# A change to a kernel

A Trainium2 kernel in raw Bass. Each change is traced through the code before it is run; then its result is given, and at the end why.

## The inputs

From the reference program:

~~~python
kernel_name = 'mk_flamingo_gated_d4_seqx_r8_1bf298'
~~~

The reference program's inputs, by name, type and shape:

~~~text
x: float32 [1, 1024, 128]
ctx_1024: float32 [1, 6404, 128]
mask_Bx1xS2_bf1: bool [1, 1, 6404]
g_xattn: float32 [4]
g_ffn: float32 [4]
L0_xattn_Wq: float32 [128, 128]
L0_xattn_bq: float32 [128]
L0_xattn_Wk: float32 [128, 128]
L0_xattn_bk: float32 [128]
L0_xattn_Wv: float32 [128, 128]
L0_xattn_bv: float32 [128]
L0_xattn_Wo: float32 [128, 128]
L0_xattn_bo: float32 [128]
L0_ffn_q_node_w: float32 [15, 128]
L0_ffn_q_node_b: float32 [15]
L0_ffn_q_w1: float32 [16, 128, 64]
L0_ffn_q_b1: float32 [16, 64]
L0_ffn_q_w2: float32 [16, 64, 128]
L0_ffn_q_b2: float32 [16, 128]
L0_ffn_k_node_w: float32 [15, 128]
L0_ffn_k_node_b: float32 [15]
L0_ffn_k_w1: float32 [16, 128, 64]
L0_ffn_k_b1: float32 [16, 64]
L0_ffn_k_w2: float32 [16, 64, 128]
L0_ffn_k_b2: float32 [16, 128]
L0_ffn_v_node_w: float32 [15, 128]
L0_ffn_v_node_b: float32 [15]
L0_ffn_v_w1: float32 [16, 128, 64]
L0_ffn_v_b1: float32 [16, 64]
L0_ffn_v_w2: float32 [16, 64, 128]
L0_ffn_v_b2: float32 [16, 128]
L1_xattn_Wq: float32 [128, 128]
L1_xattn_Wkv: float32 [128, 256]
L1_xattn_Wout: float32 [128, 128]
L1_xattn_bout: float32 [128]
L1_ffn_router_w: float32 [128, 14]
L1_ffn_rms_w: float32 [14, 128]
L1_ffn_w1: float32 [14, 128, 256]
L1_ffn_w2: float32 [14, 256, 128]
L1_ffn_rms_w_s: float32 [2, 128]
L1_ffn_w1_s: float32 [2, 128, 256]
L1_ffn_w2_s: float32 [2, 256, 128]
L2_xattn_Wq: float32 [128, 128]
L2_xattn_bq: float32 [128]
L2_xattn_Wk: float32 [128, 128]
L2_xattn_bk: float32 [128]
L2_xattn_Wv: float32 [128, 128]
L2_xattn_bv: float32 [128]
L2_xattn_ln_gamma: float32 [128]
L2_xattn_ln_beta: float32 [128]
L2_ffn_Wg: float32 [8, 128, 512]
L2_ffn_Wu: float32 [8, 128, 512]
L2_ffn_Wd: float32 [8, 512, 128]
L3_xattn_Wq: float32 [128, 128]
L3_xattn_bq: float32 [128]
L3_xattn_Wk: float32 [128, 128]
L3_xattn_bk: float32 [128]
L3_xattn_Wv: float32 [128, 128]
L3_xattn_bv: float32 [128]
L3_xattn_Wo: float32 [128, 128]
L3_xattn_bo: float32 [128]
L3_ffn_w_router: float32 [128, 8]
L3_ffn_wi: float32 [8, 128, 512]
L3_ffn_wo: float32 [8, 512, 128]
~~~

## The kernel

This version passes the check below. Parts that the changes do not touch are left out, as marked.

~~~python
from contextlib import ExitStack
import concourse.bass as bass
from concourse import mybir
F32 = mybir.dt.float32
BF16 = mybir.dt.bfloat16
F32R = mybir.dt.float32r
I32 = mybir.dt.int32
U8 = mybir.dt.uint8
ALU = mybir.AluOpType
ACT = mybir.ActivationFunctionType
X_AXIS = mybir.AxisListType.X
P = 128
S = 1024
D = 128
NT = S // P
CTX = 6404
H = 16
HD = D // H
NC = -(-CTX // P)
LAST = CTX - (NC - 1) * P
TC = 3
# ... lines 22 to 27 stand in the diff
PIECES = PARTS * HD
PROD = PARTS * PIECES
SROWS = PROD + 1 + PARTS
HALF = P // 2
T8 = H // 2
SCALE = float(HD) ** -0.5
# ... lines 34 to 36 left out
VC = HD + 1
ATT = ("L0", "L1", "L3")
NSW = 4
# ... lines 40 to 43 left out
        self.eng, self.sem, self.n = eng, sem, 0
    def __call__(self, ins):
        ins.then_inc(self.sem, 1)
        self.n = self.n + 1
        self.eng.wait_ge(self.sem, self.n)
# ... lines 49 to 62 stand in the diff
        for _qh in range(2):
            _nx = (NT // 2) * (_qh + 1) if ATT[_a] == "L1" else 0
            SWEEPS.append(Sweep(len(SWEEPS), _a, _hh, _qh, _nx, SWEEPS))
def flamingo_decoder(nc, t, out, ks, v_scr, q_scr, m_scr, row_scr):
    with ExitStack() as ctx:
        def sb(name, shape, dt=F32):
            return ctx.enter_context(nc.sbuf_tensor(name, shape, dt))
        def sem(name):
            return ctx.enter_context(nc.semaphore(name))
# ... lines 72 to 77 stand in the diff
        head_of = sb("head_of", [P, 32], BF16)
        stair = sb("stair", [P, P], BF16)
        upper = sb("upper", [P, P], BF16)
        ones_row = sb("ones_row", [1, P])
        zero_one = sb("zero_one", [P, 2, P])
# ... lines 83 to 90 left out
        wo = sb("wo", [P, 3, D])
# ... lines 92 to 105 left out
        kparts = sb("kparts", [P, PARTS, TC, 3, P], F32R)
        gram = sb("gram", [P, D + 1])
        sum_bk = sb("sum_bk", [P, D])
# ... lines 109 to 114 stand in the diff
        mask_f = sb("mask_f", [64, P])
        mask_fill = sb("mask_fill", [64, 2, P])
# ... lines 117 to 127 left out
        with nc.sbuf_tensor("q_parts", [P, PARTS, S], F32R) as q_parts:
            pass
        accs = sb("accs", [P, 4, S])
# ... lines 131 to 134 left out
        bound_row = sb("bound_row", [1, H])
        bound_max = sb("bound_max", [1, 1])
        flag = sb("flag", [1, 3], I32)
        with nc.sbuf_tensor("wide", [P, H, S], BF16) as wide:
# ... lines 139 to 147 stand in the diff
        kparts2 = [kparts[:, :, :, :, :], spare[:, 0:at_v].bitcast(F32R).rearrange("p (s c a k) -> p s c a k", s=PARTS, c=TC, a=3)]
        v_next2 = [v_next[:, :, :, :, :], spare[:, at_v:at_v + TC * 2 * H * VC].rearrange("p (c a h v) -> p c a h v", c=TC, a=2, h=H)]
        at_c = [TC * (D + 1) * i for i in range(UNROLL)]
        c_in = [c_in0[:, :, :]] + [spare2[:, o:o + TC * (D + 1)].rearrange("p (c d) -> p c d", c=TC) for o in at_c[:-1]]
        c_T = [c_T0[:, :], spare2[:, at_c[-1]:at_c[-1] + TW]]
        rden = sb("rden", [P, NT, H])
# ... lines 154 to 161 stand in the diff
        w_in = sem("w_in")
        wv_in = sem("wv_in")
        b_in = sem("b_in")
        w_late = sem("w_late")
        rows_in = sem("rows_in")
        rows_ready = sem("rows_ready")
        rows_out = sem("rows_out")
# ... lines 169 to 186 left out
        v_final = sem("v_final")
# ... lines 188 to 202 left out
        qn_ps = sem("qn_ps")
        bound_ready = sem("bound_ready")
# ... lines 205 to 211 stand in the diff
        acc_ev = sem("acc_ev")
# ... lines 213 to 217 left out
        mx_in = [sem(f"mx_in{a}") for a in range(3)]
# ... lines 219 to 223 left out
        mx_out = [sem(f"mx_out{a}") for a in range(3)]
# ... lines 225 to 228 left out
        def by_head(ap):
# ... lines 230 to 235 stand in the diff
            return qs[:, T8 // 2 * (u // 8) + u % 4, 512 * i:512 * i + 512]
        def norm_stats(chain, src):
            v = nc.vector
            for n in range(NT):
                last = v.bn_stats(ln_st[:, n, :], src[:, n, :])
# ... lines 241 to 245 left out
        def norm(dve, chain, src, dst, j, done=None, stats=True):
# ... lines 247 to 278 left out
        NODES, LEAVES, DEPTH = 15, 16, 4
        HC = LEAVES * 64 // P
# ... lines 281 to 284 left out
        probs_flat = probs[:, :, :, :].rearrange("p i e n -> p (i e n)")
# ... lines 286 to 289 left out
        B1_AT, RMS_AT = 3 * NODES, 3 * NODES + 3 * HC
# ... lines 291 to 299 stand in the diff
        qkv = [accs[:, n, :] for n in range(3)]
        v_tok = accs[:, 3, :]
        prob_q = [probs_flat[:, S * i:S * i + S] for i in range(2)]
        prob_T = [probs_flat[:, S * (2 + i):S * (3 + i)] for i in range(2)]
# ... lines 304 to 307 left out
        E1, E1S, HID1 = 14, 2, 256
        E2, E3, HID3, CAP = 8, 8, 512, 64
        rw1 = sb("rw1", [P, E1])
        rw3 = sb("rw3", [P, E3])
# ... lines 312 to 322 stand in the diff
        l2bq = sb("l2bq", [P, 1])
        gamma_b = sb("gamma_b", [P, 2, D])
        moe_acc = kf[:, :]
        moe_hid = [probs_flat, accs_flat]
# ... lines 327 to 404 left out
        def moe_sp(sp, m, parts, then=None):
# ... lines 406 to 458 left out
        def const_pool(g, chain):
# ... lines 460 to 465 left out
                         allow_small_or_imprecise_dtypes=True))
# ... lines 467 to 473 stand in the diff
        def between_pool(pool, a):
            if a == 1:
                m = MOE[0]
                pool.wait_ge(f_cols, 1)
                def scale(e, i, loads):
                    pool.wait_ge(e_in[i], loads)
                    nc.gpsimd.tensor_tensor(eA[i][:, 0:HID1], eA[i][:, 0:HID1],
                                             cols_w[:, bass.ds(e + RMS_AT, 1)].to_broadcast([P, HID1]), ALU.mult).then_inc(e_scaled, 1)
# ... lines 482 to 488 left out
                nc.gpsimd.tensor_tensor(flat, flat, mask_T[:, 0:NC].unsqueeze(2).to_broadcast([P, NC, H * VC]), ALU.mult).then_inc(v_final, 1)
        def moe_pe(pe, m, hT):
            te = nc.tensor
            def up(e, i, loads, first=False):
                pe.wait_ge(e_in[i], loads)
                if m.scaled:
                    pe.wait_ge(e_scaled, e + 1)
                for k in range(m.units):
                    c, half = divmod(k, 2)
# ... lines 498 to 506 left out
            def down(e, i, loads, first=False):
# ... lines 508 to 514 left out
                for n in range(NT):
                    for c in range(m.chunks):
                        last = te.matmul(PS[:, 6 + n // 4, n % 4 * P:n % 4 * P + P], moe_hid[i][:, S * c + P * n:S * c + P * n + P],
                                         eC[i][:, P * c:P * c + P], start=(c == 0 and (m.gated or (first and n % 4 == 0))), stop=True,
                                         skip_group_check=True)
# ... lines 520 to 545 left out
        def moe_dve(dve, m):
            v = nc.vector
            def mul(e, i):
                if not m.up:
                    return
                for k in range(m.units):
                    c, half = divmod(k, 2)
# ... lines 553 to 585 left out
        def router_dve(dve, chain, n_e, i):
# ... lines 587 to 599 left out
            for s, src in ((s1, pr), (s2, lg)):
# ... lines 601 to 605 left out
                if s is s1:
# ... lines 607 to 612 stand in the diff
            chain(v.tensor_tensor(b3, ps, node_b[:, :].unsqueeze(1).to_broadcast([P, NT, 3 * NODES]), ALU.add))
            chain(v.tensor_scalar(b3, b3, 0.0, None, ALU.is_ge))
            for l in range(DEPTH):
                w = 2 ** l
                dst = leaf[:, :, 0:LEAVES] if l == DEPTH - 1 else paths[l + 1][:, :, :]
                dst = dst.rearrange("p m (w s) -> p m w s", s=2)
# ... lines 619 to 653 left out
        def fff_act(act):
            sc = nc.scalar
# ... lines 656 to 659 left out
            for u in range(3 * 2 * HC):
# ... lines 661 to 664 left out
                col = B1_AT + HC * net + k // 2
# ... lines 666 to 829 left out
        def between_pe(pe, a):
# ... lines 831 to 856 left out
            if a == 2:
# ... lines 858 to 863 left out
                te.matmul(c2, ones[:, :], egate[:, :, 0:E3], start=True, stop=False)
                te.matmul(c2, tri[:, :], egate[:, :, E3:2 * E3], start=False, stop=True).then_inc(r_cum, 1)
                moe_pe(pe, MOE[2], xT)
        def xk_part(i, c):
# ... lines 868 to 874 stand in the diff
        MAX_OUT = 16 * (PARTS + 2) + KEYS_IN
        USES = [(NTILE + 1) // 2, NTILE // 2]
        STORES = 16 * PARTS * 2
# ... lines 878 to 886 left out
        def _(sp):
            ctx_rows = t["ctx_1024"][0]
            def load_ctx(j, off, n=TC):
                sp.dma_start(c_in[off % UNROLL][:, 0:n, 0:D],
                             ctx_rows[bass.ds(at(j, off, TW, 0), n * P), :].rearrange("(c p) d -> p c d", p=P)).then_inc(c_loaded[off % UNROLL], 16)
# ... lines 892 to 900 left out
            def k_step(j, off, ahead=TC):
                b = off % 2
                for c, done in enumerate((k_act, k_low)):
                    sp.wait_ge(done, at(j, off, 3, 3))
                    for e in range(2):
                        sp.dma_start(key_scr[bass.ds(at(j, off, TC, 0), TC), :, e, c].rearrange("c a d t k -> (d t) (c a) k"),
                                     kparts2[b][HALF * e:HALF * e + HALF, c].bitcast(F32).rearrange("p c a k -> p (c a) k")).then_inc(k_out[b], 16)
# ... lines 908 to 920 left out
            for a in range(3):
                def load_keys(b, c, hh, done):
                    for e in range(2):
                        parts = key_scr[bass.ds(c, 1), a, e, :, :, hh * (T8 // 2):(hh + 1) * (T8 // 2), :].rearrange("c s d t k -> (c s d) (t k)")
                        sp.dma_start(kr[b][HALF * e:HALF * e + PROD, :, :].bitcast(F32).rearrange("r t k -> r (t k)"),
# ... lines 926 to 936 stand in the diff
                        sp.wait_ge(k_low, 3 * NTILE + i + 1)
                        for c in range(PARTS):
# ... lines 939 to 961 stand in the diff
                    sp.wait_ge(mx_out[a], 16 * PARTS)
# ... lines 963 to 969 stand in the diff
                    if s.w % NSW == 0 and ATT[a] == "L1":
# ... lines 971 to 989 stand in the diff
                between_sp(sp, a, load_values)
# ... lines 991 to 994 left out
        def _(pool):
# ... lines 996 to 1028 left out
            g.memset(zero_one[:, 1, :], 1.0)
            chain(g.memset(valid[:, :], 1.0))
            chain(g.affine_select(out=valid[:, :], in_=valid[:, :], compare_op=ALU.is_ge, fill=0.0,
                                  base=CTX - 1, pattern=[[-1, P]], channel_multiplier=-P))
# ... lines 1033 to 1039 stand in the diff
                chain(g.memset(one_row[HALF * e + PROD:HALF * e + PROD + 1, :], 1.0))
            for c in range(PARTS):
                for r in range(PARTS):
                    at_r = PIECES * c + HD * r
                    dst = pick[:, c].rearrange("p t (e x) -> p t e x", e=2)[:, :, :, at_r:at_r + HD]
# ... lines 1045 to 1053 left out
            for a in range(3):
                pool.wait_ge(v_final, a + 1)
                if ATT[a] == "L1":
                    pool.wait_ge(xv_ready, 1)
# ... lines 1058 to 1075 stand in the diff
            sc = nc.scalar
            chain = Chain(act, act_c)
            for a in (0, 2):
                for i, n in ((1, "bk"), (0, "bq")):
                    src = t[f"{ATT[a]}_xattn_{n}"].rearrange("(t e d o) -> e d t o", t=T8, e=2, o=1)
                    for e in range(2):
                        act.dma_start(bqk[HALF * e:HALF * e + HALF, i, a:a + 1], src[e], allow_slow_non_contiguous=True).then_inc(b_in, 16)
            for i, n in ((0, "L0_xattn_bv"), (2, "L3_xattn_bv"), (3, "L2_xattn_bk"), (4, "L2_xattn_bv")):
                act.dma_start(b5[:, i, :], t[n].partition_broadcast(P)).then_inc(b_in, 16)
            def k_step(j, off, first=False, last=False):
                b = off % 2
                buffer_out(act, k_out, STORES, j, off)
                for a in range(3):
# ... lines 1089 to 1093 left out
                    sc.activation(ksq[:, a, :], PS[:, 1 + a, 0:TW], ACT.Square, bias=bqk[:, 1, a:a + 1]).then_inc(k_act, 1)
                    if a == 0 and not last:
                        rows(j, off + 1, first)
            def rows(j, off, first=False):
# ... lines 1098 to 1100 left out
                sc.activation(c_T[off % 2], PS[:, 0, 0:TW], ACT.Copy).then_inc(ct_ready, 1)
# ... lines 1102 to 1108 left out
            act.dma_start(mask_u8[NC - 1:NC, 0:LAST], mask[(NC - 1) * P:CTX].unsqueeze(0)).then_inc(rows_in, 16)
            act.dma_start(c_last[0:LAST, 0:D], t["ctx_1024"][0][(NC - 1) * P:CTX, :]).then_inc(rows_in, 16)
            act.dma_start(x[:, :, :], t["x"][0].rearrange("(n p) d -> p n d", p=P)).then_inc(x_in, 16)
# ... lines 1112 to 1118 stand in the diff
                for i, n in enumerate(("g_xattn", "g_ffn")):
                    act.dma_start(gates_raw[:, 4 * i:4 * i + 4], t[n].partition_broadcast(P)).then_inc(w_late, 16)
            def constant_rows():
# ... lines 1122 to 1127 stand in the diff
                for i in range(2):
                    act.dma_start(rows_of[i, 0:NC], mask_fill[0:NC, i, :].unsqueeze(1).to_broadcast([NC, T8 // 2, P])).then_inc(rows_out, 16)
            with act.Fori(0, ROUNDS) as j:
# ... lines 1131 to 1140 left out
            for a in range(3):
                ln_act(act, 2 * a + (a == 2) * 2)
                if ATT[a] == "L1":
                    for i in range(2):
                        act.wait_ge(k_ps, 3 * NTILE + i + 1)
# ... lines 1146 to 1150 left out
                        sc.activation(ksq[:, :, :].rearrange("p a k -> p (a k)")[:, cols], PS[:, 4 + i, :], ACT.Square).then_inc(k_act, 1)
                for i in range(2):
# ... lines 1153 to 1155 left out
                    sc.activation(qsq[:, cols], PS[:, 2 + i, :], ACT.Square, bias=bqk[:, 0, a:a + 1]).then_inc(q_act, 1)
                for u in range(0, QU, 2):
                    act.wait_ge(qc_ps, QU * a + u + 1)
                    sc.activation(q_rows(u), PS[:, u % 4, :], ACT.Identity, bias=one_row[:, 0:1]).then_inc(qc_act, 1)
                if a == 0:
# ... lines 1161 to 1180 stand in the diff
        @block.tensor
        def _(pe):
            te = nc.tensor
            pe.wait_ge(ident_ready, 1)
            def rows(j, off, last=False):
# ... lines 1186 to 1190 left out
                for c in range(TC):
                    src = c_last[:, 0:D] if last and c == TC - 1 else c_in[b][:, c, 0:D]
# ... lines 1193 to 1201 left out
            def k_step(j, off, first=False, last=False, before_last=False):
# ... lines 1203 to 1219 left out
                for c in range(TC):
                    src = c_last[:, :] if last and c == TC - 1 else c_in[off % UNROLL][:, c, :]
# ... lines 1222 to 1237 left out
            for a in range(3):
# ... lines 1239 to 1272 left out
                if a == 0:
# ... lines 1274 to 1280 left out
                    te.transpose(PS[:, 1, 0:96], rows_w[0:96, :], ident[0:96, 0:96]).then_inc(f_cols_ps, 1)
# ... lines 1282 to 1284 left out
                    pe.wait_ge(kn_ev, NTILE)
# ... lines 1286 to 1293 left out
                with pe.If(need_max > 0):
                    def max_scores(c, hh, q0, first=False, xc=None):
                        pe.wait_ge(mx_in[a], KEYS_IN * c + (KEYS_IN * (q0 // 4) + KEYS_IN))
                        for r in range(4):
                            if not (first and hh == 0 and r < 2):
                                pe.wait_ge(mx_red[a], 4 * c + (q0 + r - 1))
                            for e in range(2):
                                for n in range(0 if xc is None else xc, NT):
# ... lines 1302 to 1308 stand in the diff
                    nx = NT if a == 1 else 0
                    for hh in range(2):
                        q0 = 4 * hh * (NC + nx)
                        max_scores(0, hh, q0, first=True)
                        with pe.Fori(1, NC) as c:
                            max_scores(c, hh, q0)
                        for xc in range(nx):
                            max_scores(NC + xc, hh, q0, xc=xc)
                    pe.wait_ge(mx_red[a], 8 * (NC + nx))
                    pe.wait_ge(mx_run[a], 8 * (NC + nx) - 8)
# ... lines 1319 to 1384 stand in the diff
                    last = te.transpose(PS[:, n // 4, n % 4 * P:n % 4 * P + P], att[:, n, :], ident[:, :])
# ... lines 1386 to 1394 left out
        def _(dve):
# ... lines 1396 to 1403 left out
            def k_step(j, off, first=False):
                b = off % 2
                buffer_out(dve, v_out, 16, j, off)
                for c in range(TC):
                    dve.wait_ge(v_ps, at(j, off, TC, c + 1))
                    bank = 4 + (off + c) % 2
# ... lines 1410 to 1443 left out
            for a in range(3):
# ... lines 1445 to 1502 left out
                with dve.If(need_max > 0):
                    def reduce_scores(c, hh, q0, first=False, xc=0):
                        for r in range(4):
# ... lines 1506 to 1509 left out
                            if first:
                                v.reduce_max(run, ps, X_AXIS).then_inc(mx_red[a], 1)
                                dve.wait_ge(mx_red[a], 4 * c + (q0 + r + 1))
                            else:
                                v.reduce_max(new, ps, X_AXIS).then_inc(mx_red[a], 1)
                                dve.wait_ge(mx_red[a], 4 * c + (q0 + r + 1))
                                v.tensor_tensor(run, run, new, ALU.max).then_inc(mx_run[a], 1)
                                dve.wait_ge(mx_run[a], 4 * c + (q0 - 4 * hh - 3 + r))
                    nx = NT if a == 1 else 0
                    for hh in range(2):
                        q0 = 4 * hh * (NC + nx)
# ... lines 1521 to 1527 left out
                    v.tensor_scalar(mneg[:, :], PS[:, 0, 0:P], -1.0, None, ALU.mult).then_inc(mx_run[a], 1)
                    dve.wait_ge(mx_run[a], n0 + 1)
                    v.tensor_copy(mparts[:, 0, :], mneg[:, :]).then_inc(mx_run[a], 1)
                    dve.wait_ge(mx_run[a], n0 + 2)
# ... lines 1532 to 1542 stand in the diff
                add_to_x(dve, (0, 1, 3)[a], PS[:, 2:4, :].rearrange("p b n -> p (b n)"), y_ps, a + 1, k)
# ... lines 1544 to 1557 left out
    v_scr = nc.dram_tensor("values", (P, NC, 2, H * VC), F32, kind="Internal").ap()
# ... lines 1559 to 1564 left out
~~~

## The check

Each version is built for the chip and then run in the instruction-level simulator with its race detector on. The run must end, and the outputs must be finite and agree with the reference within bounds. A version can fail by a data race, a semaphore race, a deadlock, NaN or inf, wrong values, a read of memory that it has not written, or a refusal by the build. The simulator fills memory that was never written with NaN and refuses most reads of bytes that still belong to an earlier tile.

## Change 1, to the kernel above

~~~diff
--- before.py
+++ after.py
@@ -22,6 +22,10 @@
 NTILE = NC // TC
 TW = TC * P
 UNROLL = 4
+FULL = NC - 1
+BODY = 2 * TC
+ROUNDS_S = FULL // TC
+RING = 6
 SPLIT = 3
 KROWS = SPLIT * HD
 PARTS = 2
@@ -49,14 +53,16 @@
 class Sweep:
     def __init__(self, w, a, hh, qh, nx, before):
         self.w, self.a, self.hh, self.qh, self.nx = w, a, hh, qh, nx
-        self.n = NC + nx
+        self.n = FULL + nx
         self.chunks = sum(s.n for s in before)
-        self.pairs = 4 * self.chunks
-        self.groups = 2 * self.chunks
-        self.ring = [sum(-(-(s.n - b) // TC) for s in before) for b in range(TC)]
-        self.aligned = all(s.n % TC == 0 for s in before[-1:])
+        self.quads = 2 * self.chunks
+        self.groups = 4 * self.chunks
+    def buf(self, c):
+        return (self.chunks + c) % TC
+    def uses(self, c):
+        return (self.chunks + c) // TC
     def seen(self, c):
-        return max(0, P * (c - NC - 4 * self.qh))
+        return max(0, P * (c - FULL - 4 * self.qh))
 SWEEPS = []
 for _a in range(len(ATT)):
     for _hh in range(2):
@@ -72,6 +78,7 @@
         PS = ctx.enter_context(nc.psum_tensor("PS", [P, 8, 512], F32))
         key_scr = nc.dram_tensor("key_pieces", (NC + NT, 3, 2, PARTS, HD, T8, P), F32, kind="Internal").ap()
         max_scr = nc.dram_tensor("maximum_pieces", (PARTS, P, P), F32, kind="Internal").ap()
+        wo_scr = nc.dram_tensor("output_rows", (3, P, D), F32, kind="Internal").ap()
         strip_scr = nc.dram_tensor("mask_strips", (2, NC + NT, T8 // 2 * P), F32, kind="Internal").ap()
         ident = sb("ident", [P, P])
         ident_b = sb("ident_b", [P, P], BF16)
@@ -109,6 +116,8 @@
         n_bv = sb("n_bv", [1, D])
         gram_v = sb("gram_v", [P, D])
         vs = sb("vs", [P, NC + NT, H, VC])
+        with nc.sbuf_tensor("p_left", [P, 512], F32) as p_left:
+            pass
         v_next = sb("v_next", [P, TC, 2, H, VC])
         kmax = sb("kmax", [P, NTILE + 2])
         mask_u8 = sb("mask_u8", [64, P], U8)
@@ -139,9 +148,11 @@
             pass
         qs = sb("qs", [P, T8, S], F32R)
         kr = [sb(f"kr{b}", [P, T8 // 2, P], F32R) for b in range(TC)]
-        vr = [sb(f"vr{b}", [P, H // 2, 32]) for b in range(TC)]
-        probs = sb("probs", [P, 4, 2, 512])
-        prob = [probs[:, i] for i in range(4)]
+        vr = [sb(f"vr{b}", [P, 32 * (H // 2) + 16]) for b in range(TC)]
+        k_left = sb("k_left", [P, T8 * P + P + 32], F32R)
+        v_left = sb("v_left", [P, 2, P])
+        probs = sb("probs", [P, RING, 2, 512])
+        prob = [probs[:, i] for i in range(RING)]
         spare = probs[:, :, :, :].rearrange("p i e n -> p (i e n)")
         spare2 = accs[:, :, :].rearrange("p g n -> p (g n)")
         at_v = PARTS * 3 * TW
@@ -154,8 +165,8 @@
         att, att_T = xn, xT
         run_max = sb("run_max", [P, H, NT])
         new_max = sb("new_max", [P, 2 * NT])
-        mneg = sb("mneg", [P, P])
-        mparts = sb("mparts", [P, PARTS, P], F32R)
+        mneg = spare[:, 0:P]
+        mparts = spare[:, P:P + PARTS * P].bitcast(F32R).rearrange("p (c k) -> p c k", c=PARTS)
         ident_ready = sem("ident_ready")
         first_const = sem("first_const")
         const_ready = sem("const_ready")
@@ -205,7 +216,12 @@
         bound_in = sem("bound_in")
         flag_ready = sem("flag_ready")
         kr_in = [sem(f"kr_in{b}") for b in range(TC)]
+        left_in = sem("left_in")
+        wo_out = sem("wo_out")
         v_copied = sem("v_copied")
+        left_ready = sem("left_ready")
+        left_done = sem("left_done")
+        left_used = sem("left_used")
         s_ready = sem("s_ready")
         p_ready = sem("p_ready")
         pv_done = sem("pv_done")
@@ -230,6 +246,9 @@
             return ap.rearrange("p (t e d) -> p e d t", t=T8, e=2)
         def edt(ap):
             return ap.rearrange("p (e d t) -> p e d t", e=2, d=HD)
+        def left_blocks(rows, e, hh):
+            start = T8 // 2 * P * hh + LAST * e
+            return rows[:, start:start + T8 // 2 * (P + 32)].rearrange("r (t x) -> r t x", x=P + 32)[:, :, 0:LAST]
         QU = 2 * T8
         def q_rows(u):
             i = u // 4 % 2
@@ -291,9 +310,15 @@
         node_b = sb("node_b", [P, 3 * NODES])
         leaf_b2 = sb("leaf_b2", [96, 3, D])
         leaf_sel = sb("leaf_sel", [96, HC, P], BF16)
-        bits = sb("bits", [P, NT * 3, NODES])
-        paths = [None] + [sb(f"path{l}", [P, NT * 3, 2 ** l]) for l in range(1, DEPTH)]
-        leaf = sb("leaf", [P, NT * 3, 32])
+        used = 4096
+        def scratch(shape):
+            nonlocal used
+            n = shape[0] * shape[1]
+            used += n
+            return probs_flat[:, used - n:used].rearrange("p (a b) -> p a b", b=shape[1])
+        bits = scratch([NT * 3, NODES])
+        paths = [None] + [scratch([NT * 3, 2 ** l]) for l in range(1, DEPTH)]
+        leaf = scratch([NT * 3, 32])
         leaf_T = wide32[0:96, 6 * S:7 * S]
         leaf_Tb = wide32[0:96, 7 * S:7 * S + S // 2].bitcast(BF16)
         hid = [probs_flat[:, 512 * r:512 * r + 512] for r in range(4)]
@@ -312,11 +337,7 @@
         countdown = sb("countdown", [P, LEAVES])
         tri = sb("tri", [P, P])
         ones = sb("ones", [P, P])
-        logit = sb("logit", [P, NT, E1])
-        rprob = sb("rprob", [P, NT, E1])
-        work = sb("work", [P, NT, E1])
-        sel1 = sb("sel1", [P, NT, E1])
-        sel2 = sb("sel2", [P, NT, E1])
+        logit, rprob, work, sel1, sel2 = (scratch([NT, E1]) for _ in range(5))
         egate = sb("egate", [P, NT, E1 + E1S])
         rmax = sb("rmax", [P, NT])
         rsum = sb("rsum", [P, NT])
@@ -467,7 +488,6 @@
             chain(g.memset(ones[:, :], 1.0))
             chain(g.affine_select(out=tri[:, :], in_=ones[:, :], compare_op=ALU.is_ge, fill=0.0,
                                   base=0, pattern=[[1, P]], channel_multiplier=-1))
-            g.memset(leaf[:, :, :], 0.0)
             g.memset(rows_w[:, :], 0.0)
             g.memset(leaf_b2[:, :, :], 0.0)
             chain(g.memset(egate[:, :, E1:E1 + E1S], 1.0))
@@ -607,6 +627,7 @@
                     chain(v.scalar_tensor_tensor(lg, s1, -2.0, pr, ALU.mult, ALU.add))
         def fff_dve(dve, chain):
             v = nc.vector
+            v.memset(leaf[:, :, :], 0.0)
             dve.wait_ge(f_node, 1)
             ps = PS[:, 2, 0:NT * 3 * NODES].rearrange("p (n m) -> p n m", n=NT)
             b3 = bits[:, :, :].rearrange("p (n m) k -> p n (m k)", n=NT)
@@ -868,7 +889,8 @@
             return kparts[:, c].rearrange("p c a k -> p (c a k)")[:, 512 * i:512 * i + 512]
         def at(j, off, per, add):
             return off * per + add if j is None else j * (UNROLL * per) + (off * per + add)
-        ROWS_OUT = 16 * (2 * TC + 1 + 2)
+        ROWS_OUT = 16 * (2 * TC + 4 + 1 + 2)
+        LEFT_IN = 16 * (8 + 4 + 16)
         KEYS_IN = 16 * 3
         BIASES_IN = 16 * (8 + 4)
         ROWS_IN = 16 * 3
@@ -926,11 +948,30 @@
                                      parts.unsqueeze(0).to_broadcast([PARTS, PIECES, T8 // 2 * P])).then_inc(done, 16)
                     row = strip_scr[a // 2, bass.ds(c, 1), :].to_broadcast([2, T8 // 2 * P])
                     sp.dma_start(kr[b][PROD:PROD + HALF + 1:HALF, :, :].bitcast(F32).rearrange("r t k -> r (t k)"), row).then_inc(done, 16)
+                def load_left(hh):
+                    for e in range(2):
+                        for r in range(PARTS):
+                            rows = slice(HALF * e + PIECES * r, HALF * e + PIECES * r + PIECES)
+                            src = key_scr[NC - 1, a, e, :, :, T8 // 2 * hh:T8 // 2 * hh + T8 // 2, 0:LAST].rearrange("s d t k -> (s d) t k")
+                            sp.dma_start(left_blocks(k_left[rows, :].bitcast(F32), e, hh), src).then_inc(left_in, 16)
+                        src = strip_scr[a // 2, NC - 1:NC, :].rearrange("c (t k) -> c t k", k=P)[:, :, 0:LAST]
+                        sp.dma_start(left_blocks(k_left[HALF * e + PROD:HALF * e + PROD + 1, :].bitcast(F32), e, hh), src).then_inc(left_in, 16)
+                def load_left_values():
+                    for head in range(H):
+                        hh, h = divmod(head, H // 2)
+                        row = 32 * (h // 2) + LAST * (h % 2)
+                        col = 32 * (h % 4) + 16 * (h // 4)
+                        sp.dma_start(v_left[row:row + LAST, hh, col:col + VC], vs[0:LAST, NC - 1, head, :]).then_inc(left_in, 16)
+                first = SWEEPS[4 * a]
                 for b in range(2):
                     sp.wait_ge(k_out[b], KEYS_OUT[b] + (STORES if a > 1 else 0))
                 sp.wait_ge(rows_out, ROWS_OUT)
                 for c in range(TC):
-                    load_keys(c, c, 0, kr_in[c])
+                    load_keys(first.buf(c), c, 0, kr_in[first.buf(c)])
+                if a:
+                    sp.wait_ge(left_used, NSW * a)
+                for hh in range(2):
+                    load_left(hh)
                 if ATT[a] == "L1":
                     for i in range(2):
                         sp.wait_ge(k_act, 3 * NTILE + i + 1)
@@ -939,23 +980,26 @@
                             for e in range(2):
                                 sp.dma_start(key_scr[NC + 4 * i:NC + 4 * i + 4, 1, e, c].rearrange("c d t k -> (d t) c k"),
                                              xk_part(i, c)[HALF * e:HALF * e + HALF, :].bitcast(F32).rearrange("p (c k) -> p c k", c=4)).then_inc(k_out[i], 16)
+                sp.wait_ge(v_final, a + 1)
+                load_left_values()
                 sp.wait_ge(bound_ready, a + 1)
                 sp.dma_start(bound_row[0:1, :], bound[32 * a:32 * a + H, 0:1]).then_inc(bound_in, 16)
                 sp.wait_ge(flag_ready, a + 1)
                 need_max = sp.value_load(flag[0:1, a:a + 1], min_val=0, max_val=1)
                 with sp.If(need_max > 0):
-                    sp.wait_ge(kr_in[0], KEYS_IN * (SWEEPS[4 * a].ring[0] + 1))
+                    home = first.buf(0)
+                    sp.wait_ge(kr_in[home], KEYS_IN * (first.uses(0) + 1))
                     for hh in range(2):
                         q0 = 4 * hh * (NC + (NT if a == 1 else 0))
                         if hh:
                             sp.wait_ge(mx_ps[a], q0)
-                        load_keys(0, 0, hh, mx_in[a])
+                        load_keys(home, 0, hh, mx_in[a])
                         with sp.Fori(1, NC) as c:
                             sp.wait_ge(mx_ps[a], q0 + 4 * c)
-                            load_keys(0, c, hh, mx_in[a])
+                            load_keys(home, c, hh, mx_in[a])
                         for c in range(NC, NC + (NT if a == 1 else 0)):
                             sp.wait_ge(mx_ps[a], q0 + 4 * c)
-                            load_keys(0, c, hh, mx_in[a])
+                            load_keys(home, c, hh, mx_in[a])
                     sp.wait_ge(mx_dve[a], 1)
                     for c in range(PARTS):
                         sp.dma_start(max_scr[c], mparts[:, c, :].bitcast(F32)).then_inc(mx_out[a], 16)
@@ -963,7 +1007,7 @@
                     for e in range(2):
                         src = max_scr.rearrange("c (t e n) k -> e c t (n k)", t=T8, e=2)[e]
                         sp.dma_start(qs[HALF * e + PROD + 1:HALF * e + SROWS, :, :].bitcast(F32), src).then_inc(mx_out[a], 16)
-                    load_keys(0, 0, 0, mx_out[a])
+                    load_keys(home, 0, 0, mx_out[a])
                     sp.wait_ge(mx_out[a], MAX_OUT)
                 sp.end_ifs()
                 for s in SWEEPS[4 * a:4 * a + 4]:
@@ -971,19 +1015,21 @@
                         for b in range(2):
                             sp.wait_ge(k_out[b], KEYS_OUT[b] + STORES)
                     for c in range(TC if s.w % NSW else 0):
-                        sp.wait_ge(s_ready, s.pairs + (4 * c - 8 if s.aligned else 0))
-                        load_keys(c, c, s.hh, kr_in[c])
-                    with sp.Fori(1, NTILE) as i:
-                        for b in range(TC):
-                            sp.wait_ge(s_ready, i * (4 * TC) + (s.pairs + 4 * b - 8))
-                            load_keys(b, i * TC + b, s.hh, kr_in[b])
-                    for c in range(NC, s.n):
-                        sp.wait_ge(s_ready, s.pairs + 4 * c - 8)
-                        load_keys(c % TC, c, s.hh, kr_in[c % TC])
+                        sp.wait_ge(s_ready, s.groups + 4 * (c - TC) + 4)
+                        load_keys(s.buf(c), c, s.hh, kr_in[s.buf(c)])
+                    with sp.Fori(1, ROUNDS_S) as i:
+                        for c in range(TC):
+                            sp.wait_ge(s_ready, i * (2 * BODY) + (s.groups + 4 * (c - TC) + 4))
+                            load_keys(s.buf(c), i * TC + c, s.hh, kr_in[s.buf(c)])
+                    for c in range(ROUNDS_S * TC, s.n):
+                        sp.wait_ge(s_ready, s.groups + 4 * (c - TC) + 4)
+                        load_keys(s.buf(c), c if c < FULL else c + 1, s.hh, kr_in[s.buf(c)])
                 end = SWEEPS[4 * a + 3]
-                sp.wait_ge(s_ready, end.pairs + 4 * end.n)
+                sp.wait_ge(s_ready, end.groups + 4 * end.n)
+                sp.wait_ge(left_ready, NSW * (a + 1))
                 def load_values():
                     sp.wait_ge(v_copied, end.chunks + end.n)
+                    sp.wait_ge(left_in, LEFT_IN * (a + 1))
                     for b in range(2):
                         sp.wait_ge(v_out[b], 16 * USES[b])
                     sp.dma_start(vs[:, 0:NC, :, :].rearrange("p c h v -> p c (h v)"), v_scr[:, :, a, :]).then_inc(v_in, 16)
@@ -1033,7 +1079,9 @@
             chain(g.memset(valid_last[:, :], 0.0))
             chain(g.memset(valid_last[0:LAST, :], 1.0))
             for b in range(TC):
-                g.memset(vr[b][:, :, :], 0.0)
+                g.memset(vr[b][:, :], 0.0)
+            g.memset(k_left[:, :].bitcast(F32), 0.0)
+            g.memset(v_left[:, :, :], 0.0)
             g.memset(one_row[:, :], 0.0)
             chain(g.memset(pick[:, :, :, :].bitcast(F32), 0.0))
             for e in range(2):
@@ -1058,18 +1106,19 @@
                 for s in SWEEPS[4 * a:4 * a + 4]:
                     h0 = s.hh * (H // 2)
                     def copy_values(b, c):
-                        g.tensor_copy(vr[b][:, :, 0:VC], vs[:, bass.ds(c, 1), h0:h0 + H // 2, :].rearrange("p o h v -> p (o h) v")).then_inc(v_copied, 1)
+                        dst = vr[b][:, 0:32 * (H // 2)].rearrange("p (h w) -> p h w", w=32)[:, :, 16:16 + VC]
+                        g.tensor_copy(dst, vs[:, bass.ds(c, 1), h0:h0 + H // 2, :].rearrange("p o h v -> p (o h) v")).then_inc(v_copied, 1)
                     for c in range(TC):
                         if s.w:
-                            pool.wait_ge(pv_done, s.groups + (2 * c - 4 if s.aligned else 0))
-                        copy_values(c, c)
-                    with pool.Fori(1, NTILE) as i:
-                        for b in range(TC):
-                            pool.wait_ge(pv_done, i * (2 * TC) + (s.groups + 2 * b - 4))
-                            copy_values(b, i * TC + b)
-                    for c in range(NC, s.n):
-                        pool.wait_ge(pv_done, s.groups + 2 * c - 4)
-                        copy_values(c % TC, c)
+                            pool.wait_ge(pv_done, s.quads + 2 * (c - TC) + 2)
+                        copy_values(s.buf(c), c)
+                    with pool.Fori(1, ROUNDS_S) as i:
+                        for c in range(TC):
+                            pool.wait_ge(pv_done, i * BODY + (s.quads + 2 * (c - TC) + 2))
+                            copy_values(s.buf(c), i * TC + c)
+                    for c in range(ROUNDS_S * TC, s.n):
+                        pool.wait_ge(pv_done, s.quads + 2 * (c - TC) + 2)
+                        copy_values(s.buf(c), c if c < FULL else c + 1)
                 between_pool(pool, a)
         @block.scalar
         def _(act):
@@ -1112,7 +1161,11 @@
             def attention_weights():
                 for a, l in enumerate(ATT):
                     act.dma_start(wq_in[:, a, :], t[f"{l}_xattn_Wq"][:, :]).then_inc(w_late, 16)
-                    act.dma_start(wo[:, a, :], t["L1_xattn_Wout" if a == 1 else f"{l}_xattn_Wo"][:, :]).then_inc(w_late, 16)
+                    w_o = t["L1_xattn_Wout" if a == 1 else f"{l}_xattn_Wo"]
+                    for hh in range(2):
+                        half = slice(HALF * hh, HALF * hh + HALF)
+                        act.dma_start(wo_scr[a, half, :].rearrange("(j g d) o -> g j (d o)", j=4, g=2),
+                                      w_o[half, :].rearrange("(g j d) o -> g j (d o)", j=4, g=2)).then_inc(wo_out, 16)
                     act.dma_start(bo[0:1, a, :], t["L1_xattn_bout" if a == 1 else f"{l}_xattn_bo"].unsqueeze(0)).then_inc(w_late, 16)
                 for i, n in enumerate(("L2_xattn_Wk", "L2_xattn_Wv", "L2_xattn_Wq")):
                     act.dma_start(l2w[:, i, :], t[n][:, :]).then_inc(w_late, 16)
@@ -1122,6 +1175,14 @@
                 for b in range(TC):
                     for e in range(2):
                         act.dma_start(kr[b][HALF * e + PROD + 1:HALF * e + SROWS, :, :].bitcast(F32), zero_one[0:PARTS * T8 // 2, 1, :]).then_inc(rows_out, 16)
+                for e in range(2):
+                    for hh in range(2):
+                        own = k_left[HALF * e + PROD + 1:HALF * e + SROWS, :].bitcast(F32)
+                        ones = zero_one[0:PARTS, 1, 0:16].rearrange("r (t k) -> r t k", k=LAST)
+                        act.dma_start(left_blocks(own, e, hh), ones).then_inc(rows_out, 16)
+                act.wait_ge(wo_out, 16 * 6)
+                for a in range(3):
+                    act.dma_start(wo[:, a, :], wo_scr[a]).then_inc(w_late, 16)
                 rows_of = strip_scr.rearrange("i c (t k) -> i c t k", k=P)
                 act.dma_start(rows_of[0, NC:NC + NT], zero_one[0:NT, 0, :].unsqueeze(1).to_broadcast([NT, T8 // 2, P])).then_inc(rows_out, 16)
                 act.wait_ge(rows_ready, 1)
@@ -1161,20 +1222,33 @@
                     act.wait_ge(w_late, WEIGHTS_LATE)
                     sc.activation(gates[:, :], gates_raw[:, :], ACT.Tanh).then_inc(wprep_ready, 1)
                 for s in SWEEPS[4 * a:4 * a + 4]:
-                    def exps(b, c, first=False, q0=0):
+                    prev = SWEEPS[s.w - 1] if s.w % NSW else None
+                    def exps(c, p, i=0, q0=0):
+                        n = s.groups + 4 * c + p
+                        act.wait_ge(s_ready, i * (2 * BODY) + (n + 1))
+                        if n >= RING or not isinstance(i, int):
+                            act.wait_ge(pv_done, i * BODY + ((n - RING) // 2 + 1))
+                        bank = 2 * (n % TC)
+                        sc.activation(prob[n % RING][:, :, q0:], PS[:, bank:bank + 2, q0:], ACT.Exp, scale=SCALE).then_inc(p_ready, 1)
+                    def exps_left(s):
+                        act.wait_ge(left_ready, s.w + 1)
+                        if s.w:
+                            act.wait_ge(left_used, s.w)
+                        sc.activation(p_left[:, :], PS[:, 6, :], ACT.Exp, scale=SCALE).then_inc(left_done, 1)
+                    for c in range(TC):
                         for p in range(4):
-                            act.wait_ge(s_ready, 4 * c + (s.pairs + p + 1))
-                            if not (first and s.w == 0 and c < 1):
-                                act.wait_ge(pv_done, 2 * c + (s.groups + p // 2 - 1))
-                            slot = (b + p) % 3
-                            sc.activation(prob[p][:, :, q0:], PS[:, 2 * slot:2 * slot + 2, q0:], ACT.Exp, scale=SCALE).then_inc(p_ready, 1)
-                    for c in range(TC):
-                        exps(c, c, True)
-                    with act.Fori(1, NTILE) as i:
-                        for b in range(TC):
-                            exps(b, i * TC + b)
-                    for c in range(NC, s.n):
-                        exps(c % TC, c, q0=s.seen(c))
+                            exps(c, p)
+                            if prev and (c, p) == (0, 1):
+                                exps_left(prev)
+                    with act.Fori(1, ROUNDS_S) as i:
+                        for c in range(TC):
+                            for p in range(4):
+                                exps(c, p, i)
+                    for c in range(ROUNDS_S * TC, s.n):
+                        for p in range(4):
+                            exps(c, p, q0=s.seen(c))
+                    if s.w % NSW == NSW - 1:
+                        exps_left(s)
                 act.wait_ge(atT_ps, a + 1)
                 sc.activation(att_T[:, :], PS[:, 0:2, :].rearrange("p b n -> p (b n)"), ACT.Copy).then_inc(atT_ready, 1)
                 between_act(act, a)
@@ -1302,7 +1376,7 @@
                                     o = PS[:, 4 * (r % 2) + 2 * e + n // 4, n % 4 * P:n % 4 * P + P]
                                     diag = xc == n
                                     own = slice(HALF * e, HALF * e + SROWS)
-                                    last = te.matmul(o, qs[own, T8 // 2 * hh + r, n * P:n * P + P], kr[0][own, r, :], start=True, stop=not diag)
+                                    last = te.matmul(o, qs[own, T8 // 2 * hh + r, n * P:n * P + P], kr[SWEEPS[4 * a].buf(0)][own, r, :], start=True, stop=not diag)
                                     if diag:
                                         last = te.matmul(o, ident_b[:, :], upper[:, :], start=False, stop=True)
                             last.then_inc(mx_ps[a], 1)
@@ -1319,66 +1393,80 @@
                     te.transpose(PS[:, 0, 0:P], run_max[:, :, :].rearrange("p h n -> p (h n)"), ident[:, :]).then_inc(mx_tp[a], 1)
                     pe.wait_ge(mx_out[a], MAX_OUT)
                 pe.end_ifs()
+                def left_scores(s):
+                    if s.w % NSW == 0:
+                        pe.wait_ge(left_in, LEFT_IN * (a + 1))
+                    if s.w:
+                        pe.wait_ge(left_done, s.w)
+                    for tt in range(T8 // 2):
+                        t8 = T8 // 2 * s.hh + tt
+                        last = te.matmul(PS[:, 6, :], k_left[:, P * t8:P * t8 + P], qs[:, t8, 512 * s.qh:512 * s.qh + 512], start=(tt == 0), stop=(tt == T8 // 2 - 1))
+                    last.then_inc(left_ready, 1)
+                def left_values(s):
+                    pe.wait_ge(left_done, s.w + 1)
+                    te.matmul(PS[:, 7, :], v_left[:, s.hh, :], p_left[:, :], start=False, stop=True, skip_group_check=True).then_inc(left_used, 1)
+                def values(s, c, g, i=0):
+                    q0 = s.seen(c)
+                    n = s.groups + 4 * c + 2 * g
+                    pe.wait_ge(p_ready, i * (2 * BODY) + (n + 2))
+                    if g == 0:
+                        pe.wait_ge(v_copied, i * TC + (s.chunks + c + 1))
+                    fresh = isinstance(i, int) and c == 0 and g == 0
+                    if fresh and s.w:
+                        pe.wait_ge(acc_ev, s.w)
+                    for j in range(4):
+                        at_v = 32 * (4 * g + j) + 16 - 16 * g
+                        last = te.matmul(PS[32 * j:32 * j + 32, 7, q0:], vr[s.buf(c)][:, at_v:at_v + 32], prob[(n + j // 2) % RING][:, j % 2, q0:],
+                                         start=fresh, stop=True, skip_group_check=True)
+                    last.then_inc(pv_done, 1)
                 for s in SWEEPS[4 * a:4 * a + 4]:
-                    if s.w:
-                        pe.wait_ge(p_ready, s.pairs)
-                    def scores(b, c, j, loads, first=False, xc=None):
-                        if j == 0:
-                            pe.wait_ge(kr_in[b], loads)
-                        if not (first and 4 * c + j < 3):
-                            pe.wait_ge(p_ready, 4 * c + (s.pairs + j - 2))
-                        for e in range(2):
-                            own = slice(HALF * e, HALF * e + SROWS)
-                            q0 = 0 if xc is None else s.seen(NC + xc)
-                            o = PS[:, 2 * ((b + j) % 3) + e, q0:]
-                            late = xc is not None and xc >= 4 * s.qh
-                            last = te.matmul(o, kr[b][own, j, :], qs[own, T8 // 2 * s.hh + j, 512 * s.qh + q0:512 * s.qh + 512], start=True, stop=not late)
-                            if late:
-                                last = te.matmul(o[:, 0:P], ident_b[:, :], stair[:, :], start=False, stop=True)
-                        last.then_inc(s_ready, 1)
-                    def values(b, c, g, first=False, q0=0):
+                    prev = SWEEPS[s.w - 1] if s.w % NSW else None
+                    def scores(c, g, i=0):
+                        b, q0 = s.buf(c), s.seen(c)
+                        late = c >= FULL + 4 * s.qh
                         if g == 0:
-                            pe.wait_ge(v_copied, c + (s.chunks + 1))
-                        pe.wait_ge(p_ready, 4 * c + (s.pairs + 2 * g + 2))
-                        if first and c == 0 and s.w:
-                            pe.wait_ge(acc_ev, s.w)
-                        for j in range(4):
-                            last = te.matmul(PS[32 * j:32 * j + 32, 6 + g, q0:], vr[b][:, 4 * g + j, :], prob[2 * g + j // 2][:, j % 2, q0:],
-                                             start=(first and c == 0), stop=True, skip_group_check=True)
-                        last.then_inc(pv_done, 1)
-                    for c in range(TC):
-                        ld = KEYS_IN * (s.ring[c] + 1)
-                        scores(c, c, 0, ld, True)
-                        scores(c, c, 1, ld, True)
-                        if c:
-                            values(c - 1, c - 1, 1, True)
-                        scores(c, c, 2, ld, True)
-                        scores(c, c, 3, ld, True)
-                        values(c, c, 0, True)
-                    with pe.Fori(1, NTILE) as i:
-                        for b in range(TC):
-                            c = i * TC + b
-                            ld = i * KEYS_IN + KEYS_IN * (s.ring[b] + 1)
-                            scores(b, c, 0, ld)
-                            scores(b, c, 1, ld)
-                            values((b - 1) % TC, i * TC + (b - 1), 1)
-                            scores(b, c, 2, ld)
-                            scores(b, c, 3, ld)
-                            values(b, c, 0)
-                    for c in range(NC, s.n):
-                        b = c % TC
-                        ld = KEYS_IN * (s.ring[b] + c // TC + 1)
-                        scores(b, c, 0, ld, xc=c - NC)
-                        scores(b, c, 1, ld, xc=c - NC)
-                        values((b - 1) % TC, c - 1, 1, q0=s.seen(c - 1))
-                        scores(b, c, 2, ld, xc=c - NC)
-                        scores(b, c, 3, ld, xc=c - NC)
-                        values(b, c, 0, q0=s.seen(c))
-                    values((s.n - 1) % TC, s.n - 1, 1, q0=s.seen(s.n - 1))
+                            pe.wait_ge(kr_in[b], i * KEYS_IN + KEYS_IN * (s.uses(c) + 1))
+                        for p in (2 * g, 2 * g + 1):
+                            n = s.groups + 4 * c + p
+                            if n >= TC or not isinstance(i, int):
+                                pe.wait_ge(p_ready, i * (2 * BODY) + (n - TC + 1))
+                            for e in range(2):
+                                own = slice(HALF * e, HALF * e + SROWS)
+                                o = PS[:, 2 * (n % TC) + e, q0:]
+                                last = te.matmul(o, kr[b][own, p, :], qs[own, T8 // 2 * s.hh + p, 512 * s.qh + q0:512 * s.qh + 512], start=True, stop=not late)
+                                if late:
+                                    last = te.matmul(o[:, 0:P], ident_b[:, :], stair[:, :], start=False, stop=True)
+                            last.then_inc(s_ready, 1)
+                    scores(0, 0)
+                    if prev:
+                        values(prev, prev.n - 1, 0)
+                        left_scores(prev)
+                    scores(0, 1)
+                    if prev:
+                        values(prev, prev.n - 1, 1)
+                        left_values(prev)
+                    for c in range(1, TC):
+                        for g in range(2):
+                            scores(c, g)
+                            values(s, c - 1, g)
+                    with pe.Fori(1, ROUNDS_S) as i:
+                        for c in range(TC):
+                            for g in range(2):
+                                scores(c, g, i)
+                                values(s, c - 1, g, i)
+                    for c in range(ROUNDS_S * TC, s.n):
+                        for g in range(2):
+                            scores(c, g)
+                            values(s, c - 1, g)
+                    if s.w % NSW == NSW - 1:
+                        left_scores(s)
+                        for g in range(2):
+                            values(s, s.n - 1, g)
+                        left_values(s)
                 pe.wait_ge(acc_ev, NSW * (a + 1))
                 for n in range(NT):
-                    for g in range(4):
-                        last = te.transpose(PS[:, n, g * P:(g + 1) * P], accs[:, g, n * P:(n + 1) * P], ident[:, :])
+                    for hh in range(2):
+                        last = te.transpose(PS[:, n, hh * P:(hh + 1) * P], accs[:, hh, n * P:(n + 1) * P], ident[:, :])
                     last.then_inc(at_ps, 1)
                 for n in range(NT):
                     pe.wait_ge(at_rd, NT * a + max(n + 1, 2))
@@ -1532,11 +1620,11 @@
                     v.tensor_tensor(mparts[:, 1, :], mneg[:, :], mparts[:, 0, :], ALU.subtract).then_inc(mx_dve[a], 1)
                 dve.end_ifs()
                 for s in SWEEPS[4 * a:4 * a + 4]:
-                    dve.wait_ge(pv_done, s.groups + 2 * s.n)
-                    v.tensor_copy(accs[:, 2 * s.hh:2 * s.hh + 2, 512 * s.qh:512 * s.qh + 512], PS[:, 6:8, :]).then_inc(acc_ev, 1)
+                    dve.wait_ge(left_used, s.w + 1)
+                    v.tensor_copy(accs[:, s.hh, 512 * s.qh:512 * s.qh + 512], PS[:, 7, :]).then_inc(acc_ev, 1)
                 for n in range(NT):
                     dve.wait_ge(at_ps, NT * a + n + 1)
-                    heads = PS[:, n, :].rearrange("p (h w) -> p h w", w=32)
+                    heads = PS[:, n, 0:2 * P].rearrange("p (h w) -> p h w", w=16)
                     chain(v.reciprocal(rden[:, n, :].unsqueeze(2), heads[:, :, HD:VC]))
                     v.tensor_tensor(att[:, n, :].rearrange("p (h d) -> p h d", h=H), heads[:, :, 0:HD],
                                     rden[:, n, :].unsqueeze(2).to_broadcast([P, H, HD]), ALU.mult).then_inc(at_rd, 1)
~~~

### Trace

**1. The diff in order.**
- Constants FULL=50, BODY=6, ROUNDS_S=16, RING=6. `Sweep` gets n=FULL+nx, quads, groups, buf and uses.
- `wo_scr` is a new DRAM tensor. `p_left` is allocated and released just before `v_next`, so by the idiom used here it appears to share its bytes.
- `vr` is 272 wide. `k_left` and `v_left` are new, `probs` has 6 slots, and `mneg`/`mparts` move into `spare`.
- New semaphores are left_in, wo_out, left_ready, left_done and left_used.
- FFF and router scratch moves into `probs_flat[4096:]`, and the leaf memset goes from Pool to DVE.
- SP gains left loads and rotated key buffers. Pool gains memsets and the rotated `vr`.
- Act permutes Wo through DRAM, writes left ones, and runs exps on a ring with `exps_left`.
- PE uses `kr[buf(0)]` for the max, scores in banks 0-5, left scores in bank 6 and one accumulator in bank 7.
- DVE makes a one-bank copy and reads heads at width 16.

**2. Chunk coverage.** NC=51 and LAST=4. Prologue c=0..2, Fori i=1..15 gives 3..47, and the tail is 48, 49. Chunk 50 is the left one. For L1, c=50 maps to key 51=NC through `c if c < FULL else c + 1`. `seen(50+xc)` = 128(xc-4qh), floored at 0. `late = c >= FULL + 4 * s.qh` matches.

**3. Key ring.** Sweep 1 has chunks=50, so buf(0)=2 and uses(0)=16. Buffer 2 earlier held chunks 2,5,..,47, which is 16 loads, so the wait for 48*17 is exact. The SP reload waits for s_ready ≥ 4(G-3)+4, which is every score of the old occupant. At i=1, c=0, w=0 the value is 12-8=4, and chunk 0 is finished. The loop step of 3 keeps the buffer fixed. The max branch uses `home` in SP and `buf(0)` in PE, the same buffer.

**4. Probability ring.** Exp n overwrites slot n%6 after pv_done ≥ (n-6)//2+1. For n=6 that is 1, the group reading 0 and 1. In the loop with n=1, i=1 it is 6-2=4, and the true n=13 gives 4. Banks are 2(n%3). Scores n waits for p_ready ≥ n-2, meaning exp n-3 is done. `values(s, -1, 0, i)` at w=0 has n=-4, slot 2. The true n=8 gives slot 2, p_ready 10 and v_copied 3. The middle trip i=8, c=1, p=0 is n=100, asking p_ready 98. The tail c=48 asks 190 for n=192.

**5. Can the sweep boundary deadlock?** Let G be the new sweep's groups, a multiple of 4. `scores(0, 0)` needs p_ready G-2 and G-1, and the last old exp needs pv_done G/2-3 with G/2-2 already issued. `left_scores(prev)` needs left_done ≥ prev.w, given during the earlier sweep. `scores(0, 1)` needs p_ready G+1, and Act's exps 0 and 1 need at most pv_done G/2-2. Act then runs `exps_left(prev)`, needing left_ready ≥ prev.w + 1 and left_used ≥ prev.w. PE's `left_values` waits for that exp only after both earlier steps. Exp 3 needs G/2-1, given by the first old value group. No cycle. The final sweep runs left_scores, values and left_values while Act calls exps_left after its loop, also without one.

**6. Accumulator.** `start=fresh` is true only for c=0, g=0, once in each of four quadrants. The Trainium skill's page on PSUM says such a start clears the `has_written` bits of that bank × quadrant and its own write sets them on the columns it writes, here all 512, so group 1 and the left matmul add. The fresh write waits for `acc_ev, s.w`. DVE's copy waits for left_used, issued by the last PE write of that sweep, and matmuls complete in order. Bank 6 is rewritten only after left_done.

**7. Value layout.** Head h sits at vr columns 32h+16..32h+24. For g=0 the slice starts at 32j+16 and puts it at rows 32j. For g=1 it starts at 32(4+j) and puts it at 32j+16. The other columns are memset zeros, and the largest end is 256. The transpose gives slot 8hh+2j+g at width 16, and the Wo rearrangement `(g j d)` to `(j g d)` uses the same order.

**8. Left chunk layout.** Blocks start at 512hh+4e+160t. In the 128-column slice t8 this is local 32t+4e. The largest slice end is 516+640=1156 of 1184. `v_left` row 32(h//2)+4(h%2) and column 32(h%4)+16(h//4) agree with both sides. Spare rows get exp(0)=1 times zero. The contraction takes all 128 rows of `qs`, and `sc.activation(q_rows(u), PS[:, u % 4, :]` fills them all for even u, DVE for odd u, so no NaN meets a zero weight.

**9. Left counts.** Twelve key and strip DMAs plus sixteen value DMAs make 28, equal to LEFT_IN/16. ROWS_OUT is 6+4+1+2=13. Reloads wait for `left_used, NSW * a`, so old matmuls have finished. `vs` is not reloaded before `sp.wait_ge(left_in, LEFT_IN * (a + 1))`. PE waits for the complete total, not for a partial DMA count.

**10. Initialisation.** Are Pool's zeros in k_left ordered before Act's ones and SP's keys? SP waits for rows_out, but Act's wait before `constant_rows` is left out. For v_left, `sp.wait_ge(v_final, a + 1)` precedes the load, and its first producer is left out too. That wait also now precedes the bound transfer. If v_final 1 depended on that transfer there would be a cycle, and the printed lines do not show one.

**11. Does p_left overwrite a live `v_next`?** It covers 2048 of 3456 bytes. Tile 16, the last, uses buffer 0, and its store counts in v_out[0]. The printed v_out wait stands in `load_values`, after layer 0, whereas the first p_left write is in sweep 1. `v_next2[1]` already shares bytes with `probs`, so its last store must already be ordered before the exps. Whether that order includes buffer 0 is in unseen lines. This remains open as a possible race.

**12. Scratch.** The sizes are 360+48+96+192+768+5*112=2024, so the end is 6120 of 6144. Hidden data of HID3 takes 4096 columns, below the scratch. DVE zeros `leaf` after its left_used waits, so PE has finished with ring slots 4 and 5. The path writes come after chained DVE operations. `mneg`/`mparts` occupy 0:384, and the DMA of mparts is waited on through mx_out before scores and exps start.

**13. Wo.** Six stores give 96 on wo_out, and three loads keep the w_late count unchanged. `constant_rows` needs `attention_weights` called first; both calls are left out. The DMA page of the Trainium skill requires a completion wait between dependent DMAs, and `act.wait_ge(wo_out, 16 * 6)` is that wait.

**14. Space.** Growth is 4736+1024+192+8192=14144 bytes and removal 9632, net about 4.5 KB per partition. The total cannot be formed.

**15. Weighing.** The counters, layouts and boundary order all close. The riskiest access is exps_left writing `p_left` over `v_next`, followed by the k_left memset. For the first, the sweep waits order reuse within attention (`act.wait_ge(left_used, s.w)`), but the hand-over from the prologue store stays unseen. No printed line shows a certain fault, so a pass is the more likely result, with a data race the main alternative.

Verdict before the run: it passes the check (chance of passing: 64 in 100).

### Result

The version passed the check. It also gave the right result on a Trainium2 chip.

## Why change 1 passed

A near version failed with a data race:

~~~text
PsumBankConflict: PSUM bank conflict (core 0): PE WRITE(PS) and the earlier Activation READ(PS) both use PSUM bank 0, partitions 0-31, and nothing orders them: the earlier instruction is Activation instruction #213 and engine PE is only synchronized with Activation instructions through #212.
Prior Instruction I-3404 : ACT Activation wait:S[pv_done]>=2 out=[dt.float32@probs_set+3072:[[6144, 128], [1, 1024]]] in=[dt.float32@PS_set:[[4096, 128], [1, 1024]], 0, 0.3535533905932738, 0] func=ActivationFunctionType.Exp  update:S[p_ready]++1
[cut]
~~~

From that version to this one:

~~~diff
--- before.py
+++ after.py
@@ -1227,5 +1227,5 @@
                         n = s.groups + 4 * c + p
                         act.wait_ge(s_ready, i * (2 * BODY) + (n + 1))
-                        if n >= RING:
+                        if n >= RING or not isinstance(i, int):
                             act.wait_ge(pv_done, i * BODY + ((n - RING) // 2 + 1))
                         bank = 2 * (n % TC)
@@ -1429,5 +1429,5 @@
                         for p in (2 * g, 2 * g + 1):
                             n = s.groups + 4 * c + p
-                            if n >= TC:
+                            if n >= TC or not isinstance(i, int):
                                 pe.wait_ge(p_ready, i * (2 * BODY) + (n - TC + 1))
                             for e in range(2):
~~~

The easiest place to break was the first rolled trip of sweep 0. There `n = s.groups + 4 * c + p` is built without the trip number, so `scores(0, 0, i)` has n=0 and 1, and `scores(0, 1, i)` starts at n=2. All are below TC=3, though at i=1 the true indices are 12, 13 and 14. The clause `or not isinstance(i, int)` keeps the wait: 12 + (0 - 3 + 1) gives `p_ready` 10, which is exp 9.

The near version had only `if n >= TC:`, so that wait was never emitted. Its message fits exactly. The named read writes `probs_set+3072`, slot 3, and waits for `pv_done` 2; exp 9 has slot 9%6=3, wait (9-6)//2+1=2, and bank 2*(9%3)=0. PE's highest earlier `p_ready` wait comes from scores 11, `p_ready` 9, which is exp 8. That is #212, so #213 is unordered. The conflicting PE write is likely scores 12 into bank 0.

The rule comes from the message and the PSUM page of the Trainium skill: two engines on one bank and quadrant must be ordered, and the chip raises an error instead of arbitrating. The near version on a chip: not run.

The trace in hindsight. The forecast was right. Step 4 decided it: it took loop indices by hand and stated that scores n waits for `p_ready` ≥ n-2. It never quoted the `isinstance` clause, nor tried PE's guard at i=1, n=0, where that statement depends on it. Steps 10, 11 and 13 rested on left-out lines. The simulator pass settles, for the simulator, the doubts about the zeros in `k_left` and `v_left`, a `v_final` cycle, and `p_left` over `v_next`. The riskiest access named in step 15 was not the one that the near version broke. Step 14 left the space total open; the build accepted it.

To carry over. When a wait inside a rolled loop is guarded by a Python comparison on an index that omits the loop variable, evaluate the guard at the smallest static index and check that the loop body still emits the wait.
